# A change to a kernel

A Trainium2 kernel in raw Bass. Each change is traced through the code before it is run; then its result is given, and at the end why.

## The inputs

The reference program's inputs, by name, type and shape:

~~~text
x: float32 [3327, 128]
adj: float32 [3327, 3327]
L0_gnn_W: float32 [128, 128]
L0_gnn_b: float32 [128]
L1_gnn_Wq: float32 [1024, 128]
L1_gnn_Wk: float32 [1024, 128]
L1_gnn_Wv: float32 [1024, 128]
L1_gnn_Wo: float32 [128, 1024]
L2_gnn_W: float32 [128, 128]
L2_gnn_b: float32 [128]
L3_gnn_weight: float32 [128, 128]
L3_gnn_att_src: float32 [1, 128]
L3_gnn_att_dst: float32 [1, 128]
~~~

## The kernel

This version passes the check below. Parts that the changes do not touch are left out, as marked.

~~~python
from contextlib import ExitStack
import concourse.bass as bass
from concourse import mybir
F32 = mybir.dt.float32
F32R = mybir.dt.float32r
I32 = mybir.dt.int32
ALU = mybir.AluOpType
ACT = mybir.ActivationFunctionType
AX = mybir.AxisListType
P = 128
N = 3327
F = 128
BLOCKS = -(-N // P)
NP = BLOCKS * P
FULL = (BLOCKS - 1) * P
LAST = N - FULL
HALF = BLOCKS // 2
HEADS = 8
BATCHES = 128
QCOLS = HEADS * F
VG = HEADS + 1
SCALE = float(F) ** -0.5
EPS = 1e-5
BANK = 512
SPLITS = 2
PARTS = SPLITS * HEADS
# ... lines 27 to 32 stand in the diff
PART_BUFS = 3
NAT_BUFS = 4
TURN_BUFS = 3
EDGE_LOADS = 3
TILE_BUFS = 3
ACC_BUFS = 3
O_BUFS = 6
DEN_COLS = 6 * P
ACT_SCALES, ROOT_AFTER = 5, 4
LEAK = 0.2
CHUNKS = ((24, 2), (0, 8), (8, 8), (16, 8))
ACROSS = 8
WIDTH = ACROSS * P
SHARE = WIDTH // 4
DVE_SLOTS = 2
ADJ_SLOTS = BLOCKS + 2
PHASES = ((0, 6), (1, 64), (0, 5), (2, 64), (0, 5), (3, 64))
# ... lines 50 to 53 left out
HIGH, BOUND, ADJ_BOUND = 30.0, 40.0, 5.0
# ... lines 55 to 57 left out
ROUND = 1.0001
POOL_BLOCKS = (0, 3, 6, 9, 13, 16, 19, 22)
SETS = ((1, 2), (4, 5), (7, 8), (10, 11, 12), (14, 15), (17, 18), (20, 21), (23, 24, 25))
RING = 4
class Chain:
    def __init__(self, eng, sem):
        self.eng, self.sem, self.n = eng, sem, 0
# ... lines 65 to 68 left out
class Memory:
    def __init__(self, nc, stack):
        self.nc, self.stack, self.used = nc, stack, []
        stack.callback(self.clear)
    def clear(self):
        if self.used:
            self.nc.clear_and_free_semaphores(self.used)
            self.nc.all_engine_barrier()
    def sb(self, name, shape, dt=F32):
        return self.stack.enter_context(self.nc.sbuf_tensor(name, list(shape), dt))
    def sem(self, name):
        self.used.append(self.nc.alloc_semaphore(name))
        return self.used[-1]
    def sems(self, name, n):
        return [self.sem(f"{name}{k}") for k in range(n)]
# ... lines 84 to 93 left out
class RowNorm:
    def __init__(self, mem, name, group):
        self.group = group
        self.stats, self.moments = mem.sb(name + "_stats", [P, BLOCKS, 6]), mem.sb(name + "_moments", [P, BLOCKS, 2])
        self.var, self.rstd, self.tmp = (mem.sb(f"{name}_{x}", [P, BLOCKS]) for x in ("var", "rstd", "tmp"))
        self.var_ready, self.root_ready, self.normed = (mem.sem(f"{name}_{x}") for x in (
            "var_ready", "root_ready", "normed"))
# ... lines 101 to 104 left out
    def moments_of(self, nc, link, x, t):
# ... lines 106 to 113 left out
        v.tensor_scalar(self.columns(self.var, t), var, EPS, None, ALU.add).then_inc(self.var_ready, 1)
    def root(self, nc, act, t):
        act.wait_ge(self.var_ready, t + 1)
        nc.scalar.activation(self.columns(self.rstd, t), self.columns(self.var, t), ACT.Sqrt).then_inc(self.root_ready, 1)
    def scale(self, nc, dve, link, x, t):
# ... lines 119 to 124 left out
class Layer:
    def __init__(self, mem, name):
        self.w = mem.sb(name + "w", [P, F])
        self.z = mem.sb(name + "z", [P, BLOCKS, F])
        self.tile = [mem.sb(f"{name}tile{b}", [P, BLOCKS, P]) for b in range(TILE_BUFS)]
        self.w_loaded, self.loaded = mem.sem(name + "w_loaded"), mem.sems(name + "loaded", TILE_BUFS)
    def load(self, sp, adj_t, i, begin=0):
        b = i % TILE_BUFS
        sp.dma_start(self.tile[b][:, begin:BLOCKS, :].rearrange("p j q -> p (j q)"),
                     adj_t[i][:, begin:BLOCKS, :].rearrange("p j q -> p (j q)")).then_inc(self.loaded[b], LOAD)
class Projection:
    def __init__(self, mem):
        self.x_t = mem.sb("qkv_x_t", [P, NP])
        self.x_two = mem.sb("qkv_x_two", [P, BLOCKS // 2, 2, P])
        self.w_t = mem.sb("wqkv_t", [P, 3 * HEADS * P])
def adjacency_phase(nc, keep, x_in, w0, b0, b2, att_src, att_dst, adj, adj_t, factors, o_rows, layer, proj):
    regular = adj[0:FULL].rearrange("(i p) m -> i p m", p=P)
    flat_t = adj_t.rearrange("i p j q -> i p (j q)")
    with ExitStack() as stack:
        mem = Memory(nc, stack)
# ... lines 145 to 155 left out
        loaded = mem.sems("adj_loaded", NAT_BUFS)
        padded, last_zeroed = mem.sem("adj_padded"), mem.sem("adj_last_zeroed")
        summed, squared = mem.sem("adj_summed"), mem.sem("adj_squared")
        turned, copied = mem.sems("half_turned", 2), mem.sems("half_copied", 2)
        made = mem.sem("g0made")
        stored, kept = mem.sems("adj_stored", TURN_BUFS), mem.sems("g0kept", TURN_BUFS)
# ... lines 162 to 167 left out
        per = len(POOL_BLOCKS) // 2
        block = stack.enter_context(nc.Block())
        def bank(h):
            begin, end, at = halves[h]
# ... lines 172 to 177 left out
        def _(sp):
            def load(i):
                b = i % NAT_BUFS
                if i < BLOCKS - 1:
                    sp.dma_start(nat[b][:, 0:N], regular[i]).then_inc(loaded[b], LOAD)
                else:
                    sp.wait_ge(last_zeroed, 1)
                    sp.dma_start(nat[b][0:112, 0:N], adj[FULL:FULL + 112]).then_inc(loaded[b], LOAD)
                    sp.dma_start(nat[b][112:LAST, 0:N], adj[FULL + 112:N]).then_inc(loaded[b], LOAD)
# ... lines 187 to 228 left out
        def _(pe):
            def turn(s, h, of):
                begin, end, at = halves[h]
# ... lines 232 to 236 left out
            def project(s, h):
                begin, end, at = halves[h]
# ... lines 239 to 276 left out
        def _(act):
            for i in range(BLOCKS):
# ... lines 279 to 297 left out
                for h in range(2):
                    of = POOL_BLOCKS[per * h]
# ... lines 300 to 380 left out
def first_phase(nc, keep, adj_t, weights, layer, proj):
    x, z, deg = keep.x, layer.z, keep.deg0
    pairs, upper = BLOCKS // 2, BLOCKS - 1
    with ExitStack() as stack:
        mem = Memory(nc, stack)
# ... lines 386 to 389 left out
        acc_ready, done, rooted = (mem.sem("g0" + n) for n in ("acc_ready", "done", "rooted"))
# ... lines 391 to 399 left out
        def w_bank(n):
            at = BANK * (ACC_BUFS + 1 + n % w_banks)
# ... lines 402 to 410 left out
        def _(pe):
# ... lines 412 to 418 left out
            for i in range(BLOCKS):
# ... lines 420 to 429 left out
                if 0 <= n < w_sets:
# ... lines 431 to 433 left out
                    for k in range(BANK // P):
                        of, h = divmod(n * BANK // P + k, HEADS)
# ... lines 436 to 475 left out
def projection_phase(nc, keep, proj, parts_of, norms_of, v_ext):
    x_t, w_t = proj.x_t, proj.w_t.rearrange("p (n h c) -> p n h c", n=3, h=HEADS)
    with ExitStack() as stack:
        mem = Memory(nc, stack)
# ... lines 480 to 483 left out
        ones_set, padded = mem.sem("v_ones_set"), mem.sem("qkv_padded")
        projected, rounded, squared = mem.sem("qk_projected"), mem.sem("qk_rounded"), mem.sem("qk_squared")
        rested, normed = mem.sem("qk_rested"), mem.sem("qk_normed")
        stored = mem.sems("qk_stored", PART_BUFS)
# ... lines 488 to 490 left out
        rows = 2 * P
# ... lines 492 to 497 left out
        def part(b, s, odd):
            return parts[b][:, s, :, odd, :].bitcast(F32R)
        def v_bank(h, rows):
            at = BANK * (6 + h % 2)
# ... lines 502 to 508 left out
        def _(sp):
            for u in range(units):
                i, b = u // 2, u % PART_BUFS
                at = slice(rows * P * i, rows * P * (i + 1))
                sp.wait_ge(rested, 2 * u + 2)
                sp.dma_start(parts_of[u % 2][:, at].rearrange("a (r k) -> r a k", k=2 * P),
                             parts[b][:, :, :, :, :].rearrange("p s h o c -> p (s h) (o c)")).then_inc(stored[b], LOAD)
                sp.wait_ge(normed, 2 * u + 2)
                sp.dma_start(norms_of[u % 2][at].rearrange("(r k) -> r k", k=2 * P),
                             norm[b][:, :, :].rearrange("p o c -> p (o c)")).then_inc(stored[b], LOAD)
# ... lines 519 to 528 left out
            for b in range(PART_BUFS):
                sp.wait_ge(stored[b], len(range(b, units, PART_BUFS)) * 2 * LOAD)
# ... lines 531 to 533 left out
        def _(pe):
            pe.wait_ge(padded, 2)
            for u in range(units):
                for odd in range(2):
                    n = 2 * u + odd
                    if n >= 3:
                        pe.wait_ge(rested, n - 2)
# ... lines 541 to 554 left out
        def _(act):
            act.wait_ge(ones_set, 2)
            for u in range(units):
                b = u % PART_BUFS
                if u >= PART_BUFS:
                    act.wait_ge(stored[b], u // PART_BUFS * 2 * LOAD)
                for odd in range(2):
                    n = 2 * u + odd
                    act.wait_ge(projected, n + 1)
                    nc.scalar.activation(part(b, 0, odd), by_head(slot(n)), ACT.Copy).then_inc(rounded, 1)
                    if n >= 2:
                        act.wait_ge(normed, n - 1)
                    nc.scalar.activation(square[odd][:, :, :].rearrange("p h c -> p (h c)"), slot(n), ACT.Square
                                         ).then_inc(squared, 1)
# ... lines 569 to 578 left out
        def _(pool):
            for b in range(2):
                nc.gpsimd.memset(v_rows[b][:, :, HEADS:VG], 1.0).then_inc(ones_set, 1)
        @block.vector
        def _(dve):
            v = nc.vector
            v.memset(proj.x_two[:, units // 2 - 1, 1, P - 1:P], 0.0).then_inc(padded, 1)
            v.memset(x_t[:, N:NP], 0.0).then_inc(padded, 1)
            for u in range(units):
                b = u % PART_BUFS
                if u >= PART_BUFS:
                    dve.wait_ge(stored[b], u // PART_BUFS * 2 * LOAD)
                for odd in range(2):
                    n = 2 * u + odd
                    dve.wait_ge(rounded, n + 1)
                    dve.wait_ge(squared, n + 1)
                    v.tensor_tensor(part(b, 1, odd), by_head(slot(n)), part(b, 0, odd), ALU.subtract).then_inc(rested, 1)
                    v.reduce_sum(norm[b][:, odd, :], square[odd][:, :, :].rearrange("p h c -> p c h"), AX.X
                                 ).then_inc(normed, 1)
def by_batch(parts):
    return bass.AP(parts.tensor, 0, [[N, BATCHES], [GROUPS, PARTS], [1, NP]])
def load_k(sp, tile, row, k_d, sem):
    for a in range(SPLITS):
        sp.dma_start(tile[row + PARTS * a:row + PARTS * (a + 1), :], k_d).then_inc(sem, LOAD)
def load_q(sp, tile, row, n, q_d, sem):
    for a in range(KROWS // HEADS):
# ... lines 605 to 616 stand in the diff
        row_top = top.rearrange("p (i d) -> p i d", d=BATCHES)
        padded, loaded = mem.sem("max_padded"), mem.sems("max_loaded", 2)
        nat_loaded, nat_scaled = mem.sem("max_nat_loaded"), mem.sem("max_nat_scaled")
        scored, maxed = mem.sems("max_scored", 8), mem.sems("max_maxed", 8)
        topped, top_turned, top_copied = mem.sems("max_topped", 2), mem.sem("max_top_turned"), mem.sem("max_top_copied")
        ps = keep.ps
        pairs = BATCHES // 2
        blocks_of = [(j, min(4, 24 - j)) for j in range(0, 24, 4)] + [(24, 1), (25, 1)]
        block = stack.enter_context(nc.Block())
# ... lines 626 to 631 stand in the diff
                sp.dma_start(nat[0:112, 0:N], adj[bass.ds(i * P, 112)]).then_inc(nat_loaded, LOAD)
                sp.dma_start(nat[112:127, 0:N], adj[bass.ds(i * P + 112, 15)]).then_inc(nat_loaded, LOAD)
                last_row = nc.s_assert_within(i * P + (P - 1) - i // (BLOCKS - 1), P - 1, N - 1,
                                              skip_runtime_bounds_check_because="i // 25 is 1 for the last i alone")
                sp.dma_start(nat[127:P, 0:N], adj[bass.ds(last_row, 1)]).then_inc(nat_loaded, LOAD)
                with sp.Fori(0, pairs) as t:
                    for b in range(2):
                        d = 2 * t + b
                        sp.wait_ge(topped[b], i * pairs + t)
                        load_k(sp, k_tile[b], 0, k_of[d], loaded[b])
                        load_q(sp, q_tile[b], 0, P, q_of[d, :, bass.ds(i * P, P)], loaded[b])
        @block.tensor
        def _(pe):
            with pe.Fori(0, BLOCKS) as i:
                with pe.Fori(0, pairs) as t:
                    for b in range(2):
                        pe.wait_ge(loaded[b], (i * pairs + t + 1) * ((K_LOADS + Q_LOADS) * LOAD))
# ... lines 649 to 659 left out
        def _(pool):
            nc.gpsimd.memset(nat[:, N:NP], 0.0).then_inc(padded, 1)
        @block.scalar
        def _(act):
            act.wait_ge(padded, 1)
            with act.Fori(0, BLOCKS) as i:
                act.wait_ge(nat_loaded, (i + 1) * (3 * LOAD))
                nc.scalar.activation(nat[:, :], nat[:, :], ACT.Copy, scale=2.0 / SCALE).then_inc(nat_scaled, 1)
        @block.vector
        def _(dve):
            v = nc.vector
            with dve.Fori(0, BLOCKS) as i:
                with dve.Fori(0, pairs) as t:
                    for b in range(2):
# ... lines 674 to 678 left out
                        for s, (j, n) in enumerate(blocks_of):
                            cols = n * P if j < BLOCKS - 1 else LAST
# ... lines 681 to 688 left out
                            v.tensor_tensor_reduce(
                                out=junk[s % 2][:, 0:cols], in0=ps[:, BANK * s:BANK * s + cols],
                                in1=nat[:, P * j:P * j + cols], scale=1.0, scalar=-3.0e38, op0=ALU.add,
                                op1=ALU.max, accum_out=segs[b][:, s:s + 1]).then_inc(maxed[s], 1)
                        for s in range(8):
                            dve.wait_ge(maxed[s], ready)
                        v.reduce_max(row_top[:, bass.ds(i, 1), bass.ds(2 * t + b, 1)].rearrange("p a d -> p (a d)"),
                                     segs[b][:, :], AX.X).then_inc(topped[b], 1)
# ... lines 697 to 718 stand in the diff
            link = Chain(dve, chain)
# ... lines 720 to 732 stand in the diff
            link(v.tensor_tensor(small[:, 0:1], small[:, 0:1], small[:, 1:2], ALU.mult))
# ... lines 734 to 768 stand in the diff
    def __init__(self, mem, adj_t, factors):
        self.adj_t, self.factors = adj_t, factors
        self.tile = mem.sb("adj_ring", [P, ADJ_SLOTS * WIDTH])
        self.loaded = mem.sems("adj_ring_loaded", BLOCKS)
    def base(self, p):
        return AHEAD * (p // 2) % ADJ_SLOTS
    def slot(self, p, j):
        if many(PHASES[p][0]) > 1:
            return (self.base(p) - FEW_BACK + j // 4) % ADJ_SLOTS
        return (self.base(p) + j) % ADJ_SLOTS
    def block(self, p, j):
        width = CHUNKS[PHASES[p][0]][1] * P
        at = WIDTH * self.slot(p, j) + (width * (j % 4) if width < WIDTH else 0)
        return self.tile[:, at:at + width]
    def keys(self, p):
        starts = [WIDTH * ((self.base(p) - back) % ADJ_SLOTS) for back in KEYS_BACK]
        return [self.tile[:, at:at + NP] for at in starts]
    def load(self, sp, p, j, factored):
        first, nb = CHUNKS[PHASES[p][0]]
        of = self.adj_t[first:first + nb, :, j, :]
        if factored and j in POOL_BLOCKS:
            of = self.factors[first:first + nb, :, POOL_BLOCKS.index(j), :]
        sp.dma_start(self.block(p, j).rearrange("p (i q) -> p i q", q=P), of.rearrange("i p q -> p i q")
# ... lines 792 to 799 stand in the diff
    shift_of = q_shift.rearrange("s d n -> d s n")
    name = f"a{len(pool_blocks)}_"
    units = 2 * BLOCKS
    by_pool = [j in pool_blocks for j in range(BLOCKS)]
    n_pool = len(pool_blocks)
    n_dve = BLOCKS - n_pool
    pool_rank = [sum(by_pool[:j]) for j in range(BLOCKS)]
    dve_rank = [j - pool_rank[j] for j in range(BLOCKS)]
    rows_of = [P] * (BLOCKS - 1) + [LAST]
    if n_pool:
# ... lines 810 to 827 left out
    first_scored = min(range(BLOCKS), key=lambda j: (scored_at(j), j))
    last_phase = len(PHASES) - 1
    chunk_of = [c for c, _ in PHASES]
    pairs_before = [sum(n for _, n in PHASES[:p]) for p in range(len(PHASES) + 1)]
    first_of = [2 * sum(n for c, n in PHASES[:p] if c == chunk_of[p]) for p in range(len(PHASES))]
    per_load = (K_LOADS + Q_LOADS + 1) * LOAD
    def loads_of(p):
        several = many(chunk_of[p]) > 1
# ... lines 836 to 852 stand in the diff
            "added", "sums_exped", "scores_exped", "multiplied", "batch_summed"))
# ... lines 854 to 860 stand in the diff
        def score_place(j):
            return 2 * BANK * (DVE_SLOTS if by_pool[j] else dve_rank[j] % DVE_SLOTS)
        def score(j):
            return ps[:, score_place(j):score_place(j) + WIDTH]
        def sums_of(k):
            b, j = divmod(k, BLOCKS)
            return dve_probs[(b * n_sets + set_of[j]) % slots][:, 0:len(sets[set_of[j]]) * WIDTH]
        def probs(k):
            b, j = divmod(k, BLOCKS)
            if by_pool[j]:
                return pool_probs[(b * n_pool + pool_rank[j]) % pool_slots][:, :]
            n = sets[set_of[j]].index(j)
            return sums_of(k)[:, n * WIDTH:(n + 1) * WIDTH]
        def beside(p, flat):
            return flat.rearrange("p (g q) -> p g q", g=4) if many(chunk_of[p]) > 1 else flat
        def adj_of(p, j):
            block = ring.block(p, j)
            return block.unsqueeze(1).to_broadcast([P, 4, SHARE]) if many(chunk_of[p]) > 1 else block
        block = stack.enter_context(nc.Block())
# ... lines 880 to 902 stand in the diff
                return BATCHES - many(c) - many(c) * d
            def load_v(c, v_at, b):
                if many(c) == 1:
                    sp.dma_start(v_tile[b][:, 0, :, :].rearrange("p j h -> p (j h)"), v_of[v_at]).then_inc(v_loaded[b], LOAD)
                else:
                    sp.dma_start(v_tile[b][:, :, :, :].rearrange("p g j h -> p g (j h)"),
                                 v_of[bass.ds(v_at, 4)].rearrange("g p x -> p g x")).then_inc(v_loaded[b], LOAD)
            def used(p, js):
                done = 2 * pairs_before[p + 1] - 1
                for j in js:
                    if by_pool[j]:
                        sp.wait_ge(multiplied, done * n_pool + pool_rank[j] + 1)
                    else:
                        sp.wait_ge(added, done * n_dve + dve_rank[j] + 1)
            def all_scored(done):
                sp.wait_ge(scores_ready[False], done * n_dve)
                if n_pool:
                    sp.wait_ge(scores_ready[True], done * n_pool)
            def all_stored(g):
                if g:
                    sp.wait_ge(stored[1 - g % 2], (g // 2 + g % 2) * per_store)
            def store(p, ready, d, b):
                c = chunk_of[p]
                sp.wait_ge(acc_read, ready)
                for g in range(4):
                    batch, at = (d, CHUNKS[c][0] * P + SHARE * g) if many(c) == 1 else (4 * d + g, CHUNKS[c][0] * P)
                    sp.dma_start(o_of[batch, :, at:at + SHARE], o_tile[b][32 * g:32 * g + VG, :]).then_inc(stored[b], LOAD)
            def next_blocks(p, js):
                for j in js:
                    sp.wait_ge(ring.loaded[j], ring.ready(p, n_pool > 0))
                    ring.load(sp, p + 1, j, n_pool > 0)
            def values(p, u):
                load_v(chunk_of[p], v_of_unit(chunk_of[p], first_of[p] + u), u % 2)
# ... lines 936 to 943 left out
            def many_steady(p):
                begin = pairs_before[p]
                with sp.Fori(0, PHASES[p][1] - 1) as t:
                    for b in range(2):
# ... lines 948 to 952 left out
                        sp.wait_ge(stored[1 - b], stores)
# ... lines 954 to 991 left out
            def next_of_few(p, j):
                sp.wait_ge(ring.loaded[j], ring.ready(p, n_pool > 0))
                ring.load(sp, p + 1, j, n_pool > 0)
            def to_many(p):
# ... lines 996 to 1006 left out
                values(p + 1, 0)
                store(p, done, d - 2, 0)
                for k in range(2, FEW_SLOTS):
                    used(p, range(4 * k, min(4 * k + 4, BLOCKS)))
                    next_blocks(p, (AHEAD + k,))
                all_stored(done - 1)
                all_scored(done)
                load(p + 1, 1, 1)
                next_blocks(p, range(keys_from + KEYS_SLOTS, BLOCKS))
# ... lines 1016 to 1024 stand in the diff
                    ring.load(sp, 0, j, False)
                    sp.wait_ge(ring.loaded[j], ring.ready(0, False))
            for p in range(last_phase):
                if many(chunk_of[p]) > 1:
                    few_steady(p)
                    to_many(p)
                else:
                    many_steady(p)
# ... lines 1033 to 1035 left out
            for n in (2, 1):
                all_stored(done - n)
                store(last_phase, done - n + 2, 2 * PHASES[last_phase][1] - n, n % 2)
            for b in range(2):
                sp.wait_ge(stored[b], pairs_before[-1] * per_store)
        @block.tensor
        def _(pe):
            def scores(k, p, unit, pair, begun):
                of, j = divmod(k, BLOCKS)
                b = of % 2
# ... lines 1046 to 1052 stand in the diff
                elif begun or of or dve_rank[j] >= DVE_SLOTS:
                    pe.wait_ge(added, (unit + of) * n_dve + (dve_rank[j] + 1 - DVE_SLOTS))
# ... lines 1055 to 1061 stand in the diff
                                               q_tile[b][row:row + SCORE_ROWS, half * n:half * (n + 1)].bitcast(F32R),
                                               start=True, stop=True)
                ins.then_inc(scores_ready[by_pool[j]], 1)
            def weigh(k, p, unit, pair):
                of, j = divmod(k, BLOCKS)
                b = of % 2
                several = many(chunk_of[p]) > 1
                if by_pool[j]:
                    pe.wait_ge(multiplied, (unit + of) * n_pool + (pool_rank[j] + 1))
                else:
                    pe.wait_ge(sums_exped, (unit + of) * n_sets + (set_of[j] + 1))
                if j == first_weighed:
                    pe.wait_ge(v_loaded[b], (pair + of // 2 + 1) * LOAD)
                    pe.wait_ge(acc_read, unit + of)
# ... lines 1076 to 1109 left out
        def _(act):
            nc.scalar.activation(warm[:, :], keep.ones[:, :], ACT.Exp)
            with act.Fori(0, pairs_before[-1]) as pair:
                for k in range(units):
                    b, j = divmod(k, BLOCKS)
                    unit = pair * 2 + b
                    if by_pool[j]:
                        act.wait_ge(scores_ready[True], unit * n_pool + (pool_rank[j] + 1))
                        nc.scalar.activation(probs(k), score(j), ACT.Exp, scale=SCALE).then_inc(scores_exped, 1)
                    elif j == sets[set_of[j]][-1]:
                        act.wait_ge(added, unit * n_dve + (dve_rank[j] + 1))
                        nc.scalar.activation(sums_of(k), sums_of(k), ACT.Exp, scale=2.0).then_inc(sums_exped, 1)
        @block.gpsimd
        def _(pool):
            def multiply(p, pair, first):
                for k in range(units):
                    b, j = divmod(k, BLOCKS)
                    if by_pool[j]:
                        if first and b == 0:
                            pool.wait_ge(ring.loaded[j], ring.ready(p, True))
                        pool.wait_ge(scores_exped, (pair * 2 + b) * n_pool + (pool_rank[j] + 1))
                        nc.gpsimd.tensor_tensor(beside(p, probs(k)), beside(p, probs(k)), adj_of(p, j),
                                                ALU.mult).then_inc(multiplied, 1)
# ... lines 1133 to 1139 left out
        def _(dve):
# ... lines 1141 to 1144 left out
            def add(p, pair, first):
                for k in range(units):
                    b, j = divmod(k, BLOCKS)
                    unit = pair * 2 + b
                    if not by_pool[j]:
                        if first and b == 0:
                            dve.wait_ge(ring.loaded[j], ring.ready(p, n_pool > 0))
                        dve.wait_ge(scores_ready[False], unit * n_dve + (dve_rank[j] + 1))
                        v.scalar_tensor_tensor(
                            out=beside(p, probs(k)), in0=beside(p, score(j)), scalar=SCALE / 2, in1=adj_of(p, j),
                            op0=ALU.mult, op1=ALU.add).then_inc(added, 1)
                    if j == FINISH_AT:
                        finish(1 - b, unit)
            v.memset(ps[:, BANK * 6:], 1.0).then_inc(cleared, 1)
# ... lines 1159 to 1164 left out
            dve.wait_ge(stored[1], (pairs_before[-1] - 1) * per_store)
            finish(1, 2 * pairs_before[-1])
class Edge:
    def __init__(self, mem):
        self.w, self.w_t = mem.sb("e_w", [P, F]), mem.sb("e_w_t", [P, F])
        self.att, self.by_dst = mem.sb("e_att", [P, P]), mem.sb("e_by_dst", [P, P])
        self.h = mem.sb("e_h", [P, BLOCKS, F])
        self.dst = mem.sb("e_dst", [P, NP])
        self.src = mem.sb("e_src", [P, BLOCKS])
        self.nat = [mem.sb(f"e_nat{b}", [P, NP]) for b in range(EDGE_LOADS)]
        self.w_loaded, self.loaded = mem.sem("e_w_loaded"), mem.sems("e_loaded", EDGE_LOADS)
    def load(self, sp, adj, i):
        b = i % EDGE_LOADS
        if i < BLOCKS - 1:
            sp.dma_start(self.nat[b][:, 0:N], adj[P * i:P * (i + 1)]).then_inc(self.loaded[b], LOAD)
        else:
            sp.dma_start(self.nat[b][0:112, 0:N], adj[FULL:FULL + 112]).then_inc(self.loaded[b], LOAD)
            sp.dma_start(self.nat[b][112:LAST, 0:N], adj[FULL + 112:N]).then_inc(self.loaded[b], LOAD)
def output_phase(nc, keep, wo, o_rows, adj_t, w2, second):
    x = keep.x
    rows = o_rows.rearrange("h (i r c) -> i r h c", r=P, c=P)
    pairs = BLOCKS // 2
    with ExitStack() as stack:
        mem = Memory(nc, stack)
# ... lines 1189 to 1196 left out
        loaded = mem.sems("o_loaded", O_BUFS)
# ... lines 1198 to 1218 left out
        def _(pe):
# ... lines 1220 to 1241 left out
            for t in range(pairs):
                for i in (2 * t, 2 * t + 1):
# ... lines 1244 to 1246 left out
                    for h in range(HEADS):
                        at = QCOLS * (i % 2) + P * h
                        ins = nc.tensor.transpose(ps[:, at:at + P], o[i % O_BUFS][:, h, :], keep.ident[:, :])
                    ins.then_inc(turned, 1)
                for i in (2 * t, 2 * t + 1):
# ... lines 1252 to 1254 left out
                    at = BANK * (4 + i % 2)
# ... lines 1256 to 1285 left out
        def _(dve):
            v = nc.vector
            link = Chain(dve, chain)
            def divide(i):
                row = o[i % O_BUFS]
# ... lines 1291 to 1303 left out
            for t in range(pairs):
# ... lines 1305 to 1307 left out
                for i in (2 * t, 2 * t + 1):
                    dve.wait_ge(projected, i + 1)
                    at = BANK * (4 + i % 2)
# ... lines 1311 to 1322 left out
        mem = Memory(nc, stack)
# ... lines 1324 to 1445 left out
def edge_phase(nc, keep, adj, out, edge):
    x, h, dst, src, nat = keep.x, edge.h, edge.dst, edge.src, edge.nat
    with ExitStack() as stack:
        mem = Memory(nc, stack)
# ... lines 1450 to 1473 left out
        half = 4 * BANK
# ... lines 1475 to 1492 left out
        def _(pe):
            pe.wait_ge(padded, EDGE_LOADS + 2)
            for i in range(BLOCKS):
                rows, begin, end = rows_of[i], i == 0, i == BLOCKS - 1
# ... lines 1497 to 1524 left out
        def _(act):
            a = nc.scalar
            act.wait_ge(src_ready, 1)
            for i in range(BLOCKS):
# ... lines 1529 to 1532 left out
                a.activation(edges[i % 2][:, :], edges[i % 2][:, :], ACT.Exp, bias=low_src[:, i:i + 1],
                             scale=1.0 - LEAK).then_inc(exped, 1)
            act.wait_ge(weighed, BLOCKS)
            a.activation(z_t[:, 0:half], ps[:, 0:half], ACT.Copy).then_inc(z_copied, 1)
            for t in range(2):
                norm.root(nc, act, t)
                act.wait_ge(shift_ready, t + 1)
                for i in by_act[t]:
                    ins = a.activation(x[:, i, :], x[:, i, :], ACT.Identity, bias=shift[:, i:i + 1],
                                       scale=norm.rstd[:, i:i + 1])
                ins.then_inc(act_scaled, 1)
        @block.gpsimd
        def _(pool):
            for b in range(EDGE_LOADS):
                nc.gpsimd.memset(nat[b][:, N:NP], 1.0).then_inc(padded, 1)
# ... lines 1548 to 1550 left out
        def _(dve):
            v = nc.vector
            link = Chain(dve, chain)
            v.tensor_scalar(low_src[:, :], src[:, :], LEAK, None, ALU.mult).then_inc(src_ready, 1)
            dve.wait_ge(padded, EDGE_LOADS + 2)
            loads = [0] * EDGE_LOADS
            for i in range(BLOCKS):
                b, rows = i % 2, rows_of[i]
# ... lines 1559 to 1561 left out
                dve.wait_ge(edge.loaded[i % EDGE_LOADS], loads[i % EDGE_LOADS])
                if i >= 2:
                    dve.wait_ge(summed, i - 1)
                v.tensor_tensor(tau[b][0:rows, :], edges[b][0:rows, :], nat_i[0:rows, :], ALU.mult).then_inc(tau_ready, 1)
# ... lines 1566 to 1568 left out
                v.tensor_tensor(both[b][0:rows, :], tau[b][0:rows, :], nat_i[0:rows, :], ALU.mult).then_inc(both_ready, 1)
# ... lines 1570 to 1575 left out
            v.tensor_copy(den_rows[:, :], ps[:, NP:8 * BANK]).then_inc(den_copied, 1)
            v.tensor_copy(z_t[:, half:NP], ps[:, half:NP]).then_inc(z_copied, 1)
# ... lines 1578 to 1580 left out
            v.reciprocal(den[:, 4 * DEN_COLS // P:BLOCKS], ps[:, NP + 1:NP + 1 + rest // P]).then_inc(den_read, 1)
            dve.wait_ge(den_read, 2)
            def join(i):
                dve.wait_ge(z_turned, min((i // 4 + 1) * 4, BLOCKS))
                v.scalar_tensor_tensor(out=x[:, i, :], in0=ps[:, P * i:P * (i + 1)], scalar=den[:, i:i + 1],
                                       in1=x[:, i, :], op0=ALU.mult, op1=ALU.add).then_inc(joined, 1)
# ... lines 1587 to 1610 left out
class Kept:
    def __init__(self, mem):
        self.ps = mem.stack.enter_context(mem.nc.psum_tensor("ps", [P, 8 * BANK], F32))
        self.x = mem.sb("x", [P, BLOCKS, F])
        self.ident = mem.sb("ident", [P, P])
        self.ones = mem.sb("ones", [P, 1])
        self.bias0, self.bias2 = mem.sb("bias0", [P, F]), mem.sb("bias2", [P, F])
        self.att_src, self.att_dst = mem.sb("att_src", [P, F]), mem.sb("att_dst", [P, 1])
        self.rowsum, self.squares = mem.sb("rowsum", [P, BLOCKS]), mem.sb("squares", [P, BLOCKS])
        self.deg0, self.deg2 = mem.sb("deg0", [P, BLOCKS]), mem.sb("deg2", [P, BLOCKS])
def program(nc, x, adj, w0, b0, wq, wk, wv, wo, w2, b2, w3, att_src, att_dst, out):
# ... lines 1622 to 1624 left out
    q_parts, k_parts = scratch("q_parts", (PARTS, GROUPS)), scratch("k_parts", (PARTS, GROUPS))
    q_norms, k_norms = scratch("q_norms", (GROUPS,)), scratch("k_norms", (GROUPS,))
    q_shift = scratch("q_shift", (SPLITS, BATCHES, NP))
    factors = scratch("factors", (BLOCKS, P, len(POOL_BLOCKS), P))
    v_ext, o_rows = scratch("v_ext", (2 * P, VROWS, VG)), scratch("o_rows", (VG, GROUPS))
    with ExitStack() as stack:
        keep = Kept(Memory(nc, stack))
        with ExitStack() as begin:
            proj = Projection(Memory(nc, begin))
            with ExitStack() as layer:
                first = Layer(Memory(nc, layer), "g0")
                adjacency_phase(nc, keep, x, w0, b0, b2, att_src, att_dst, adj, adj_t, factors, o_rows, first, proj)
                first_phase(nc, keep, adj_t, (wq, wk, wv), first, proj)
            projection_phase(nc, keep, proj, (q_parts, k_parts), (q_norms, k_norms), v_ext)
# ... lines 1639 to 1658 stand in the diff
                second = Layer(Memory(nc, layer), "g2")
                output_phase(nc, keep, wo, o_rows, adj_t, w2, second)
                second_phase(nc, keep, adj_t, adj, w3, second, edge)
            edge_phase(nc, keep, adj, out, edge)
INPUTS = ("x", "adj", "L0_gnn_W", "L0_gnn_b", "L1_gnn_Wq", "L1_gnn_Wk", "L1_gnn_Wv", "L1_gnn_Wo", "L2_gnn_W",
          "L2_gnn_b", "L3_gnn_weight", "L3_gnn_att_src", "L3_gnn_att_dst")
def kernel(**inputs):
    import numpy as np
    import concourse.bacc as bacc
# ... lines 1668 to 1678 left out
~~~

## The check

Each version is built for the chip and then run in the instruction-level simulator with its race detector on. The run must end, and the outputs must be finite and agree with the reference within bounds. A version can fail by a data race, a semaphore race, a deadlock, NaN or inf, wrong values, a read of memory that it has not written, or a refusal by the build. The simulator fills memory that was never written with NaN and refuses most reads of bytes that still belong to an earlier tile.

## Change 1, to the kernel above

~~~diff
--- before.py
+++ after.py
@@ -27,6 +27,8 @@
 KROWS = SPLITS * PARTS
 SCORE_ROWS = KROWS + SPLITS
 LOWER = P // 2
+HALVES_OF_ROWS = ((LOWER, 512), (0, 0))
+FIRST_BLOCKS = 6
 GROUPS = NP * P
 VROWS = NP + 2
 LOAD = 16
@@ -605,12 +607,38 @@
         s = a // SPLITS
         sp.dma_start(tile[row + HEADS * a:row + HEADS * (a + 1), 0:n], q_d[HEADS * s:HEADS * (s + 1)]).then_inc(sem, LOAD)
 K_LOADS, Q_LOADS = SPLITS, KROWS // HEADS
-def row_max_phase(nc, keep, adj, k_parts, q_parts, top, k_rows):
+class Rows:
+    def __init__(self, mem, k_parts, q_parts):
+        self.k_of, self.q_of = by_batch(k_parts), by_batch(q_parts)
+        self.k = [mem.sb(f"a_k{b}", [P, NP]) for b in range(2)]
+        self.q = [mem.sb(f"a_q{b}", [P, WIDTH // 2]) for b in range(2)]
+        self.loaded = [mem.sems(f"a_loaded{b}_", 2) for b in range(2)]
+        self.shift_stored = mem.sem("a_shift_stored")
+    def given(self, ring, p, d, b, tiles):
+        c = PHASES[p][0]
+        at, half = CHUNKS[c][0] * P, WIDTH // 2
+        for (row, bank), sem in zip(HALVES_OF_ROWS, self.loaded[b]):
+            if many(c) == 1:
+                first = at + (half if bank else 0)
+                yield row, sem, d, self.k[b], self.q[b][:, :], slice(first, first + half)
+            else:
+                for n in tiles:
+                    yield (row, sem, 4 * d + (2 if bank else 0) + n, (self.k[b], ring.keys(p)[b])[n],
+                           self.q[b][:, SHARE * n:SHARE * (n + 1)], slice(at, at + SHARE))
+    def load(self, sp, ring, p, d, b, tiles=(0, 1)):
+        for row, sem, batch, k_to, q_to, cols in self.given(ring, p, d, b, tiles):
+            load_k(sp, k_to, row, self.k_of[batch], sem)
+            load_q(sp, q_to, row, cols.stop - cols.start, self.q_of[batch, :, cols], sem)
+    def load_shift(self, sp, ring, shift_of, p, d, b, tiles=(0, 1)):
+        for row, sem, batch, _, q_to, cols in self.given(ring, p, d, b, tiles):
+            sp.dma_start(q_to[row + KROWS:row + SCORE_ROWS, 0:cols.stop - cols.start], shift_of[batch, :, cols]
+                         ).then_inc(sem, LOAD)
+def row_max_phase(nc, keep, adj, k_parts, q_parts, top, rows):
     k_of, q_of = by_batch(k_parts), by_batch(q_parts)
     with ExitStack() as stack:
         mem = Memory(nc, stack)
         nat = mem.sb("max_nat", [P, NP])
-        k_tile = [k_rows[b][0:KROWS, :] for b in range(2)]
+        k_tile = [rows.k[b][0:KROWS, :] for b in range(2)]
         q_tile = [mem.sb(f"max_q{b}", [KROWS, P]) for b in range(2)]
         junk = [mem.sb(f"max_junk{b}", [P, BANK]) for b in range(2)]
         segs = [mem.sb(f"max_segs{b}", [P, 8]) for b in range(2)]
@@ -626,6 +654,8 @@
         @block.sync
         def _(sp):
             sp.wait_ge(padded, 1)
+            for sem in rows.loaded[0]:
+                sp.wait_ge(sem, 2 * (K_LOADS + Q_LOADS) * LOAD)
             with sp.Fori(0, BLOCKS) as i:
                 for b in range(2):
                     sp.wait_ge(topped[b], i * pairs)
@@ -697,22 +727,32 @@
             dve.wait_ge(top_turned, 1)
             v.tensor_copy(top[:, 0:N], ps[:, 0:N]).then_inc(top_copied, 1)
             v.memset(top[:, N:NP], 0.0)
-def bound_phase(nc, keep, q_norms, k_norms, top, flag, ring, k_tile):
+def shift_parts(ring):
+    return [ring.tile[:, 4 * WIDTH * n:4 * WIDTH * n + NP] for n in range(SPLITS)]
+def bound_phase(nc, keep, q_norms, k_norms, flag, ring, rows, q_shift):
+    part = shift_parts(ring)
     with ExitStack() as stack:
         mem = Memory(nc, stack)
-        q_len, k_len = mem.sb("b_q_len", [P, N]), mem.sb("b_k_len", [P, N])
-        k_top, small = mem.sb("b_k_top", [P, 1]), mem.sb("b_small", [P, 2])
+        q_len, k_len, top = mem.sb("b_q_len", [P, N]), mem.sb("b_k_len", [P, N]), mem.sb("b_top", [P, NP])
+        k_top, q_top, small = mem.sb("b_k_top", [P, 1]), mem.sb("b_q_top", [P, 1]), mem.sb("b_small", [P, 2])
         most, all_most = mem.sb("b_most", [P, 2]), mem.sb("b_all_most", [P, 2])
-        k_loaded, q_loaded = mem.sem("b_k_loaded"), mem.sem("b_q_loaded")
-        squared, rooted = mem.sem("b_squared"), mem.sem("b_rooted")
+        k_loaded, q_loaded, ones_set = mem.sem("b_k_loaded"), mem.sem("b_q_loaded"), mem.sem("b_ones_set")
+        k_topped, q_topped, rooted = mem.sem("b_k_topped"), mem.sem("b_q_topped"), mem.sem("b_rooted")
+        rounded, rested = mem.sem("b_rounded"), mem.sem("b_rested")
         mosts, most_known, chain = mem.sem("b_mosts"), mem.sem("b_most_known"), mem.sem("b_chain")
         block = stack.enter_context(nc.Block())
         @block.sync
         def _(sp):
             sp.dma_start(k_len[:, :], k_norms[0:BATCHES * N].rearrange("(d n) -> d n", n=N)).then_inc(k_loaded, LOAD)
             sp.dma_start(q_len[:, :], q_norms[0:BATCHES * N].rearrange("(d n) -> d n", n=N)).then_inc(q_loaded, LOAD)
-            for j in range(BLOCKS):
+            sp.wait_ge(ones_set, 2)
+            rows.load(sp, ring, 0, 0, 0)
+            for j in range(FIRST_BLOCKS):
                 ring.load(sp, 0, j, True)
+            sp.wait_ge(rounded, 1)
+            sp.dma_start(q_shift[0], part[0]).then_inc(rows.shift_stored, LOAD)
+            sp.wait_ge(rested, 1)
+            sp.dma_start(q_shift[1], part[1]).then_inc(rows.shift_stored, LOAD)
         @block.vector
         def _(dve):
             v = nc.vector
@@ -720,13 +760,15 @@
             v.memset(top[:, N:NP], 0.0)
             v.reduce_max(most[:, 1:2], keep.squares[:, :], AX.X).then_inc(mosts, 1)
             dve.wait_ge(k_loaded, LOAD)
-            link(v.reduce_max(k_top[:, :], k_len[:, :], AX.X))
+            v.reduce_max(k_top[:, :], k_len[:, :], AX.X).then_inc(k_topped, 1)
             dve.wait_ge(q_loaded, LOAD)
-            v.tensor_scalar(q_len[:, :], q_len[:, :], k_top[:, 0:1], None, ALU.mult).then_inc(squared, 1)
+            v.reduce_max(q_top[:, :], q_len[:, :], AX.X).then_inc(q_topped, 1)
             dve.wait_ge(rooted, 1)
-            v.reduce_max(most[:, 0:1], q_len[:, :], AX.X).then_inc(mosts, 1)
-            link(v.tensor_scalar(top[:, 0:N], q_len[:, :], ROUND, HIGH / SCALE, ALU.mult, ALU.subtract))
-            link(v.tensor_scalar(top[:, 0:N], top[:, 0:N], 0.0, None, ALU.max))
+            link(v.tensor_scalar(top[:, 0:N], k_len[:, :], -ROUND, HIGH / SCALE, ALU.mult, ALU.add))
+            v.tensor_scalar(part[0].bitcast(F32R), top[:, :], 0.0, None, ALU.min).then_inc(rounded, 1)
+            dve.wait_ge(rounded, 1)
+            v.scalar_tensor_tensor(out=part[1].bitcast(F32R), in0=top[:, :], scalar=0.0,
+                                   in1=part[0].bitcast(F32R), op0=ALU.min, op1=ALU.subtract).then_inc(rested, 1)
             dve.wait_ge(most_known, 1)
             link(v.tensor_scalar(small[:, 0:1], all_most[:, 0:1], BOUND / (SCALE * ROUND), None, ALU.is_le))
             link(v.tensor_scalar(small[:, 1:2], all_most[:, 1:2], ADJ_BOUND * ADJ_BOUND, None, ALU.is_le))
@@ -734,35 +776,39 @@
             link(v.tensor_copy(flag[:, :], small[:, 0:1]))
         @block.scalar
         def _(act):
-            act.wait_ge(squared, 1)
-            nc.scalar.activation(q_len[:, :], q_len[:, :], ACT.Sqrt).then_inc(rooted, 1)
+            act.wait_ge(k_topped, 1)
+            act.wait_ge(q_loaded, LOAD)
+            nc.scalar.activation(k_len[:, :], q_len[:, :], ACT.Sqrt, scale=k_top[:, 0:1]).then_inc(rooted, 1)
+            act.wait_ge(q_topped, 1)
+            nc.scalar.activation(most[:, 0:1], q_top[:, :], ACT.Sqrt, scale=k_top[:, 0:1]).then_inc(mosts, 1)
         @block.gpsimd
         def _(pool):
             for b in range(2):
-                nc.gpsimd.memset(k_tile[b][:, :], 1.0)
-                nc.gpsimd.memset(ring.keys(0)[b], 1.0)
+                nc.gpsimd.memset(rows.k[b][:, :], 1.0).then_inc(ones_set, 1)
+                nc.gpsimd.memset(ring.keys(0)[b], 1.0).then_inc(ones_set, 1)
             pool.wait_ge(mosts, 2)
             nc.gpsimd.partition_all_reduce(all_most[:, :], most[:, :], P, bass.bass_isa.ReduceOp.max).then_inc(most_known, 1)
-def shift_phase(nc, keep, top, q_shift):
+def shift_phase(nc, keep, top, q_shift, ring, rows):
+    part = shift_parts(ring)
     with ExitStack() as stack:
         mem = Memory(nc, stack)
-        part = [mem.sb(f"s_part{s}", [P, NP]) for s in range(SPLITS)]
-        rounded, rested, stored = mem.sem("s_rounded"), mem.sem("s_rested"), mem.sem("s_stored")
+        rounded, rested = mem.sem("s_rounded"), mem.sem("s_rested")
         block = stack.enter_context(nc.Block())
         @block.sync
         def _(sp):
             sp.wait_ge(rounded, 1)
-            sp.dma_start(q_shift[0], part[0][:, :]).then_inc(stored, LOAD)
+            sp.dma_start(q_shift[0], part[0]).then_inc(rows.shift_stored, LOAD)
             sp.wait_ge(rested, 1)
-            sp.dma_start(q_shift[1], part[1][:, :]).then_inc(stored, LOAD)
-            sp.wait_ge(stored, SPLITS * LOAD)
+            sp.dma_start(q_shift[1], part[1]).then_inc(rows.shift_stored, LOAD)
+            sp.wait_ge(rows.shift_stored, 2 * SPLITS * LOAD)
         @block.vector
         def _(dve):
             v = nc.vector
-            v.tensor_scalar(part[0][:, :].bitcast(F32R), top[:, :], -1.0, None, ALU.mult).then_inc(rounded, 1)
+            dve.wait_ge(rows.shift_stored, SPLITS * LOAD)
+            v.tensor_scalar(part[0].bitcast(F32R), top[:, :], -1.0, None, ALU.mult).then_inc(rounded, 1)
             dve.wait_ge(rounded, 1)
-            v.scalar_tensor_tensor(out=part[1][:, :].bitcast(F32R), in0=top[:, :], scalar=-1.0,
-                                   in1=part[0][:, :].bitcast(F32R), op0=ALU.mult, op1=ALU.subtract).then_inc(rested, 1)
+            v.scalar_tensor_tensor(out=part[1].bitcast(F32R), in0=top[:, :], scalar=-1.0,
+                                   in1=part[0].bitcast(F32R), op0=ALU.mult, op1=ALU.subtract).then_inc(rested, 1)
 def many(c):
     return ACROSS // CHUNKS[c][1]
 class AdjRing:
@@ -792,8 +838,8 @@
                      ).then_inc(self.loaded[j], LOAD)
     def ready(self, p, factored):
         return (p + 1 if factored else p + 2) * LOAD
-def attention_phase(nc, keep, ring, k_tile, pool_blocks, k_parts, q_parts, q_shift, v_ext, o_rows):
-    k_of, q_of = by_batch(k_parts), by_batch(q_parts)
+def attention_phase(nc, keep, ring, rows, pool_blocks, q_shift, v_ext, o_rows):
+    k_tile, q_tile, loaded = rows.k, rows.q, rows.loaded
     v_of = bass.AP(v_ext.tensor, VROWS * VG + (BATCHES - 1) * BLOCKS * VG,
                    [[(VROWS - BLOCKS) * VG, BATCHES], [VROWS * VG, P], [1, VG * BLOCKS]])
     o_of = bass.AP(o_rows.tensor, 0, [[N, BATCHES], [GROUPS, VG], [1, NP]])
@@ -836,17 +882,16 @@
         return per_load * (1 + several), LOAD if several and p else 0
     loads_before = [sum(n * loads_of(k)[0] + loads_of(k)[1] for k, (_, n) in enumerate(PHASES[:p]))
                     for p in range(len(PHASES))]
-    def loads_to(p, pair):
+    twice = 0 if n_pool else 2 * (K_LOADS + Q_LOADS) * LOAD
+    def loads_to(p, pair, b):
         per, extra = loads_of(p)
-        return (pair - pairs_before[p] + 1) * per + (loads_before[p] + extra)
+        return (pair - pairs_before[p] + 1) * per + (loads_before[p] + extra + (0 if b else twice))
     with ExitStack() as stack:
         mem = Memory(nc, stack)
-        q_tile = [mem.sb(f"{name}q{b}", [P, WIDTH // 2]) for b in range(2)]
         v_tile = [mem.sb(f"{name}v{b}", [P, 4, BLOCKS, VG]) for b in range(2)]
         dve_probs = [mem.sb(f"{name}probs{n}", [P, set_size[n] * WIDTH]) for n in range(slots)]
         pool_probs = [mem.sb(f"{name}pool_probs{b}", [P, WIDTH]) for b in range(pool_slots)]
         o_tile = [mem.sb(f"{name}o{b}", [P, SHARE]) for b in range(2)]
-        loaded = [mem.sems(f"{name}loaded{b}_", 2) for b in range(2)]
         v_loaded, cleared = mem.sems(name + "v_loaded", 2), mem.sem(name + "cleared")
         scores_ready = mem.sems(name + "scores_ready", 2)
         added, sums_exped, scores_exped, multiplied, batch_summed = (mem.sem(name + x) for x in (
@@ -854,7 +899,6 @@
         warm = mem.sb(name + "warm", [P, 1])
         acc_read, stored = mem.sem(name + "acc_read"), mem.sems(name + "stored", 2)
         ps = keep.ps
-        halves_of_rows = ((LOWER, BANK), (0, 0))
         keys = [[(k_tile[b], ring.keys(p)[b]) for b in range(2)] for p in range(len(PHASES))]
         per_store = 4 * LOAD
         acc = [ps[:, BANK * (6 + b):BANK * (6 + b) + SHARE] for b in range(2)]
@@ -880,23 +924,10 @@
         @block.sync
         def _(sp):
             def load(p, d, b, tiles=(0, 1)):
-                c = chunk_of[p]
-                at, half = CHUNKS[c][0] * P, WIDTH // 2
-                for (row, bank), sem in zip(halves_of_rows, loaded[b]):
-                    if many(c) == 1:
-                        first = at + (half if bank else 0)
-                        given = [(d, k_tile[b], q_tile[b][:, :], slice(first, first + half))]
-                    else:
-                        given = [(4 * d + (2 if bank else 0) + n, keys[p][b][n], q_tile[b][:, SHARE * n:SHARE * (n + 1)],
-                                  slice(at, at + SHARE)) for n in tiles]
-                    for batch, k_to, q_to, cols in given:
-                        width = cols.stop - cols.start
-                        load_k(sp, k_to, row, k_of[batch], sem)
-                        load_q(sp, q_to, row, width, q_of[batch, :, cols], sem)
-                        sp.dma_start(q_to[row + KROWS:row + SCORE_ROWS, 0:width], shift_of[batch, :, cols]
-                                     ).then_inc(sem, LOAD)
+                rows.load(sp, ring, p, d, b, tiles)
+                rows.load_shift(sp, ring, shift_of, p, d, b, tiles)
             def set_ones(p, b):
-                for (row, bank), sem in zip(halves_of_rows, loaded[b]):
+                for (row, bank), sem in zip(HALVES_OF_ROWS, loaded[b]):
                     at = slice(row + KROWS, row + SCORE_ROWS)
                     sp.dma_start(keys[p][b][1][at, :], k_tile[b][at, :]).then_inc(sem, LOAD)
             def v_of_unit(c, d):
@@ -1016,9 +1047,15 @@
                 sp.wait_ge(batch_summed, done)
                 values(p + 1, 1)
                 store(p, done + 1, d - 1, 1)
-            for b in range(2):
-                load(0, b, b)
-                values(0, b)
+            sp.wait_ge(rows.shift_stored, (1 if n_pool else 2) * SPLITS * LOAD)
+            if not n_pool:
+                rows.load(sp, ring, 0, 0, 0)
+            rows.load_shift(sp, ring, shift_of, 0, 0, 0)
+            values(0, 0)
+            for j in range(FIRST_BLOCKS, BLOCKS):
+                ring.load(sp, 0, j, True)
+            load(0, 1, 1)
+            values(0, 1)
             for j in range(BLOCKS):
                 sp.wait_ge(ring.loaded[j], ring.ready(0, True))
                 if not n_pool:
@@ -1046,7 +1083,7 @@
                 several = many(chunk_of[p]) > 1
                 if j == first_scored:
                     for sem in loaded[b]:
-                        pe.wait_ge(sem, loads_to(p, pair + of // 2))
+                        pe.wait_ge(sem, loads_to(p, pair + of // 2, b))
                 if by_pool[j]:
                     if begun or of or pool_rank[j]:
                         pe.wait_ge(scores_exped, (unit + of) * n_pool + pool_rank[j])
@@ -1055,7 +1092,7 @@
                 place = score_place(j)
                 half = SHARE if several else WIDTH // 2
                 for n in range(1 + several):
-                    for row, bank in halves_of_rows:
+                    for row, bank in HALVES_OF_ROWS:
                         at = place + bank + half * n
                         ins = nc.tensor.matmul(ps[:, at:at + half],
                                                keys[p][b][n][row:row + SCORE_ROWS, P * j:P * (j + 1)].bitcast(F32R),
@@ -1639,20 +1676,19 @@
         with ExitStack() as heads:
             mem = Memory(nc, heads)
             ring = AdjRing(mem, adj_t, factors)
-            k_tile = [mem.sb(f"a_k{b}", [P, NP]) for b in range(2)]
-            with ExitStack() as bound_stack:
-                mem = Memory(nc, bound_stack)
-                top = mem.sb("top", [P, NP])
-                flag = mem.sb("flag", [P, 1], mybir.dt.int32)
-                bound_phase(nc, keep, q_norms, k_norms, top, flag, ring, k_tile)
-                bounded = nc.values_load(flag[0:1, 0:1], min_val=0, max_val=1)
-                with nc.If(bounded < 1):
-                    row_max_phase(nc, keep, adj, k_parts, q_parts, top, k_tile)
-                shift_phase(nc, keep, top, q_shift)
+            rows = Rows(mem, k_parts, q_parts)
+            flag = mem.sb("flag", [P, 1], mybir.dt.int32)
+            bound_phase(nc, keep, q_norms, k_norms, flag, ring, rows, q_shift)
+            bounded = nc.values_load(flag[0:1, 0:1], min_val=0, max_val=1)
             with nc.If(bounded < 1):
-                attention_phase(nc, keep, ring, k_tile, (), k_parts, q_parts, q_shift, v_ext, o_rows)
+                with ExitStack() as again:
+                    mem = Memory(nc, again)
+                    top = mem.sb("top", [P, NP])
+                    row_max_phase(nc, keep, adj, k_parts, q_parts, top, rows)
+                    shift_phase(nc, keep, top, q_shift, ring, rows)
+                attention_phase(nc, keep, ring, rows, (), q_shift, v_ext, o_rows)
             with nc.Else():
-                attention_phase(nc, keep, ring, k_tile, POOL_BLOCKS, k_parts, q_parts, q_shift, v_ext, o_rows)
+                attention_phase(nc, keep, ring, rows, POOL_BLOCKS, q_shift, v_ext, o_rows)
         with ExitStack() as tail:
             edge = Edge(Memory(nc, tail))
             with ExitStack() as layer:
~~~

### Trace

1. Hunks in order.
- Constants: `HALVES_OF_ROWS = ((64, 512), (0, 0))`, `FIRST_BLOCKS = 6`.
- `Rows`: owns `a_k0/1`, `a_q0/1`, `a_loaded{b}_{0,1}`, `a_shift_stored`, now living across phases; `load` and `load_shift` split the old `load`.
- `row_max_phase`: takes `rows.k`; SP waits on `rows.loaded[0]`.
- `shift_parts`: two views of `ring.tile`.
- `bound_phase`, memory and SP: local `top`, new semaphores; waits `ones_set >= 2`, loads K/Q for unit 0, ring blocks 0 to 5, stores both shift parts.
- `bound_phase`, DVE: `k_top`, `q_top`, `top`, `part[0]`, `part[1]`.
- `bound_phase`, ACT and Pool: two Sqrt with a pointer scale; four memsets increment `ones_set`.
- `shift_phase`: parts in the ring, `shift_stored` counts.
- `attention_phase`: `twice`, `loads_to(p, pair, b)`, local tiles and semaphores removed, new SP prologue, PE wait.
- `program`: `row_max_phase` and `shift_phase` move into the attention `If`.

2. Numbers. `BLOCKS = 26`, `NP = 3328`, `PARTS = 16`, `KROWS = 32`, `SCORE_ROWS = 34`, `WIDTH = 1024`, `SHARE = 256`, `K_LOADS = 2`, `Q_LOADS = 4`. Phase 0 uses chunk 0 = `(24, 2)`, so `many = 4`. `rows.load(sp, ring, 0, 0, 0)` yields, per row half, n = 0 into `self.k[0]` and n = 1 into `ring.keys(0)[0]`. Each semaphore of `loaded[0]` gets 2 × 6 × 16 = 192.

3. Are the ones in place before the early K load? Pool issues k[0], keys[0], k[1], keys[1], each `.then_inc(ones_set, 1)`. SP runs `sp.wait_ge(ones_set, 2)` and then writes rows 64:96 and 0:32 of `k[0]` and `keys(0)[0]`. These are the tiles of the first two memsets. All four increments come from one engine. The Trainium skill, "GPSIMD Engine Reference", states that an instruction completes when all eight cores are done and that each core starts N+1 after finishing its share of N. With every core taking the four memsets in that order, the value 2 stands for the first two. Memsets three and four touch `k[1]` and `keys(0)[1]`, first loaded by `load(0, 1, 1)` in the attention block. Whether `keys(0)[0]` and `keys(0)[1]` overlap depends on `KEYS_BACK`, which is left out.

4. Do the shift parts collide with other ring users? `part[0]` is columns 0:3328 (slots 0 to 3), `part[1]` is 4096:7424 (slots 4 to 7). Phase 0 blocks sit in slot `(0 - FEW_BACK + j // 4) % 28` and keys at `(0 - back) % 28`, both counted back from slot 28. `FEW_BACK`, `KEYS_BACK` and `AHEAD` are left out, so the sum cannot be formed. Later loads into slots 0 to 7 are issued by SP after `sp.wait_ge(rows.shift_stored, (1 if n_pool else 2) * SPLITS * LOAD)`, which closes store against overwrite.

5. ACT overwrites `k_len` with `Sqrt(q_len * k_top)`. The DVE read of `k_len` ends at `k_topped`, and ACT waits `k_topped >= 1` and `q_loaded >= 16`. `q_len` is now only read, by both engines, in SBUF. `most[:, 0:1]` waits `q_topped`; `mosts` reaches 2 from one DVE and one ACT increment, and Pool waits for the full 2. Value: sqrt(max q × k_top) equals the old maximum of sqrt(q × k_top). A `[P, 1]` fp32 scale in SBUF is legal for ACT.

6. Shift value. Old: part = −max(x·ROUND − H, 0). New: `top = -ROUND·x + H`, part = min(top, 0). These are equal. Column `N` has `top = 0`, so part is 0. `part[1] = min(top, 0) − part[0]` is the rounding rest as before.

7. Who orders `v.memset(top[:, N:NP], 0.0)` before the new read `top[:, :]`? The memset carries no increment. In the old code the read lay in `shift_phase`, a block later. Now the reader is on the same engine in the same block. The Trainium skill, "VectorE: DVE Perf Modes", warns that a same-engine read after write is unsafe without a semaphore. Between the two lie `link(v.tensor_scalar(top[:, 0:N], ...))` and three other DVE ops. The body of `Chain` is left out; its printed use between producer and consumer marks it as increment plus wait. The same page gives a semaphore or one intervening DVE op as removing the stale read, and both are present. `part[1]` reads `part[0]` after `dve.wait_ge(rounded, 1)`.

8. `small` and `flag`: `all_most` is read after `dve.wait_ge(most_known, 1)`, unchanged. The removed wait `squared` is replaced by the waits of step 5.

9. Stores in flight at block end. `bound_phase` does not wait for `shift_stored`, `rows.loaded[0]` or `ring.loaded`. All three belong to the `heads` memory and are not cleared by the inner `Memory`. Sources and targets are `ring.tile`, `rows.k`, `rows.q` and DRAM, none freed. Two DMAs share `shift_stored`; every wait asks for the full 32 or 64.

10. Bounded path, `n_pool = 8`, `twice = 0`. `per_load = 7 × 16 = 112`, doubled to 224 in phase 0. `loaded[0]`: 192 from `bound_phase` plus `load_shift` 2 × 16 = 224; `loads_to(0, 0, 0) = 224`. `loaded[1]`: `load(0, 1, 1)` gives 192 + 32 = 224. Pair 1 asks for 448, pair 5 for 1344; `load` adds the same total per call as before. The `q_shift` read follows `shift_stored >= 32`. `load_shift` writes rows 96:98 and 32:34 of `q[0]`, disjoint from the Q rows 64:96 and 0:32 that may still be in flight.

11. Ring counts. Blocks 0 to 5 load in `bound_phase`, 6 to 25 in the prologue, once each with `True`; `ready(0, True) = 16` is met for each j. Unfactored, the reload brings 32 = `ready(0, False)`.

12. Unbounded path. `row_max_phase` waits 192 on both semaphores before overwriting `k[b][0:32]`; rows 32:34 keep their ones. `shift_phase` DVE waits `shift_stored >= 32` before rewriting the parts, and SP waits 64. Attention reloads: 192 + 192 + 32 = 416 = 224 + `twice` (192). For b = 1 the count stays 224. The new `top` is written `0:N` and `N:NP` at the end of `row_max_phase`; its earlier use as `row_top` is per column, 26 × 128 = 3328.

13. Space and build. `bound_phase` gains `a_q` (4 KiB) and 8 bytes: ring 112 KiB, keys 26, q 4, three wide tiles about 39, `keep` about 16, near 197 KiB. In attention `a_q` only moves, `flag` adds 4 bytes of data, and `top` is freed first; `set_size` and `slots` are left out. F32R outputs of `tensor_scalar` and `scalar_tensor_tensor` keep their operand form, both inputs starting at partition 0. `bank` in `HALVES_OF_ROWS` is still 512.

14. Weighing. No fault follows from the printed lines on either branch. The open points are the slot constants of step 4 and the shared `ones_set` count of step 3. The riskiest new access is the early K load over freshly set tiles, closed by `sp.wait_ge(ones_set, 2)`; next is the read of `top[:, N:NP]`, closed by the `link` before it. The forecast is a pass; a failure would most likely be a race at one of these places.

Verdict before the run: it passes the check (chance of passing: 70 in 100).

### Result

The version passed the check. It also gave the right result on a Trainium2 chip.

## Why change 1 passed

A near version failed with a data race:

~~~text
RaceCondition: Single-core race (core 0)
WRITE(a8_v0) without proper synchronization with prior op READ(flag) which is Activation_sequencer instruction #472, but this WRITE is only synchronized with Activation_sequencer instructions through #470. The current op is SDMA packets on HWDGE queue of SP (qSPDynamicHW) engines 0,1,2,3,4,5,6,7,8,9,10,11,12,13,14,15 (#219 on engine 0).
Prior Instruction I-4981 : ACT TensorLoad out=[R[Activation_tmp_load_flag_4979]] in=[dt.int32@flag_set:[[1, 1], [1, 1]]] 
[cut]
~~~

From that version to this one:

~~~diff
--- before.py
+++ after.py
@@ -1678,9 +1678,7 @@
             ring = AdjRing(mem, adj_t, factors)
             rows = Rows(mem, k_parts, q_parts)
-            with ExitStack() as bound_stack:
-                mem = Memory(nc, bound_stack)
-                flag = mem.sb("flag", [P, 1], mybir.dt.int32)
-                bound_phase(nc, keep, q_norms, k_norms, flag, ring, rows, q_shift)
-                bounded = nc.values_load(flag[0:1, 0:1], min_val=0, max_val=1)
+            flag = mem.sb("flag", [P, 1], mybir.dt.int32)
+            bound_phase(nc, keep, q_norms, k_norms, flag, ring, rows, q_shift)
+            bounded = nc.values_load(flag[0:1, 0:1], min_val=0, max_val=1)
             with nc.If(bounded < 1):
                 with ExitStack() as again:
~~~

The exposed place is `flag`. `nc.values_load(flag[0:1, 0:1], min_val=0, max_val=1)` appears in the message as a register load on the Activation sequencer (`ACT TensorLoad`, I-4981). In the near version `flag` lived in `bound_stack`, which closed right after that load. Its bytes were handed to `a8_v0`, that is `v_tile[0]` of the branch with 8 pool blocks. SP writes that tile by DMA, likely in `values(0, 0)`. The message names the pair: the read is instruction #472, and the write is ordered only through #470. SP's wait on `rows.shift_stored` covers two DMA stores, not the Activation sequencer. `Memory.clear` issues its barrier only `if self.used`, and that inner memory took no semaphore.

The rule comes from the message and the code: bytes freed without a barrier can be rewritten while a sequencer load is outstanding. The line that keeps this version right is `flag = mem.sb("flag", [P, 1], mybir.dt.int32)` on the `heads` memory, which stays open over both branches, so no attention tile shares those bytes. The original kernel also kept `flag` in `bound_stack`. There `shift_phase` ran unconditionally between the load and attention, and it ended in `clear_and_free_semaphores` and `all_engine_barrier`. This change moves that phase into the unbounded branch. The near version on a chip is not run.

The trace in hindsight. Two details are false, and neither decides the result. Step 13 gives `bound_phase` 8 more bytes beside `a_q`, but only `q_top` is new there, 4 bytes of data, since `flag` was already live. Step 3 calls `load(0, 1, 1)` the first load of `k[1]`, which holds on the bounded branch only; on the unbounded branch `row_max_phase` loads `rows.k[1][0:KROWS]` before it. The trace missed the decisive risk: step 13 counted `flag` only as space, and no step listed the `shift_phase` barrier that the bounded branch loses. Steps 9, 10 and 12 closed the count and in-flight risks; 192, 224, 416, 448 and 1344 recount. Steps 3 and 4 rested on the left-out `KEYS_BACK`, `FEW_BACK` and `AHEAD`, step 7 on the left-out body of `Chain`, and step 13 on a partial sum. The result settles that the kernel fits and that, on the branch taken, `ones_set` and the ring slots raised no race. Which branch ran is not stated, although the near message shows the pooled one.

To carry over. When a change moves a phase that ends in a barrier into one branch, check every tile freed before the branch, including one read only by `values_load`. Either it stays allocated over both branches, or a barrier, or a wait that covers that read, must stand between that read and the next write of its bytes by another engine.
